# A change to a kernel

A Trainium2 kernel in Tile for eight cores. Each change is traced through the code before it is run; then its result is given, and at the end why.

## The inputs

From the reference program:

~~~python
kernel_name = 'mk_macaron_d1_jaxref_r4_59a0f5'
~~~

The reference program's inputs, by name, type and shape, before any split over the cores:

~~~text
L0_attn_x: bfloat16 [8, 1024, 256]
L0_attn_W: bfloat16 [256, 256]
L0_attn_k_norm_w: bfloat16 [16]
L0_attn_o_norm_w: bfloat16 [256]
L0_attn_o_norm_b: bfloat16 [256]
L0_attn_eta_raw: bfloat16 [16]
L0_attn_lam_logit: bfloat16 [16]
L0_ffn_wf: bfloat16 [256, 256]
L0_ffn_uf: bfloat16 [256, 256]
L0_ffn_bf: bfloat16 [256]
L0_ffn_wi: bfloat16 [256, 256]
L0_ffn_ui: bfloat16 [256, 256]
L0_ffn_bi: bfloat16 [256]
L0_ffn_wc: bfloat16 [256, 256]
L0_ffn_uc: bfloat16 [256, 256]
L0_ffn_bc: bfloat16 [256]
L0_ffn_wo: bfloat16 [256, 256]
L0_ffn_uo: bfloat16 [256, 256]
L0_ffn_bo: bfloat16 [256]
L0_ffn_in_c: bfloat16 [256]
~~~

## The kernel

This version passes the check below.

~~~python
import numpy as np
import ml_dtypes
import concourse.bass as bass
import concourse.tile as tile
from concourse import mybir
from concourse.libnrt import PhysicalAddress, get_dma_mask_from_physical, logical_to_physical_core_id
BF = mybir.dt.bfloat16
F32 = mybir.dt.float32
I32 = mybir.dt.int32
ALU = mybir.AluOpType
ACTF = mybir.ActivationFunctionType
GROUPS = [list(range(8))]
EPS_RMS = float(np.finfo(np.float32).eps)
def input_shard_spec():
    return {"L0_attn_x": (None, ("core_a", "core_b", "hbm"), None)}
def _consts():
    p = np.arange(128)
    bf, f, s, o = {}, {}, {}, {}
    bf["ident"] = np.eye(128)
    bf["neg"] = -np.eye(128)
    bf["m8"] = p[:, None] // 16 == np.arange(8)[None, :]
    bf["i32"] = p[:, None] % 32 == np.arange(32)[None, :]
    bf["s0"] = p[:, None] % 32 - 16 == np.arange(16)[None, :]
    bf["aug"] = (p[:, None] == np.arange(128)[None, :]) & (p[:, None] % 32 >= 16)
    f["m8"] = p[:, None] // 16 == np.arange(8)[None, :]
    f["m4"] = p[:, None] // 32 == np.arange(4)[None, :]
    f["h4"] = (p[:, None] // 16) % 4 == np.arange(4)[None, :]
    h = np.arange(16)
    s["ohbh"] = p[None, :] % 16 == h[:, None]
    s["oh4"] = p[None, :] // 32 == h[:, None] % 4
    s["hq"] = h[:, None] // 4 == np.arange(4)[None, :]
    s["id16"] = np.eye(16)
    s["ones"] = np.ones((16, 128))
    m = np.arange(33)
    j = p % 32
    to = np.zeros((33, 16, 128))
    for i in range(16):
        to[:, i, :] = (32 - m[:, None] == 16 + i - j[None, :]) & (j[None, :] < 16)
    o["to"] = to.reshape(33, 2048)
    o["e1"] = 32 - m[:, None] == j[None, :] + 1
    o["e2"] = 32 - m[:, None] == 31 - j[None, :]
    return bf, f, s, o
def _pack(d, dt):
    offs, arrs, o = {}, [], 0
    for k, v in d.items():
        offs[k] = (o, v.shape[1])
        arrs.append(v.astype(np.float32))
        o += v.shape[1]
    return np.ascontiguousarray(np.concatenate(arrs, 1).astype(dt)), offs
class K:
    pass
def kernel(tc, ins, outs):
    with tc.sbuf_pool(name="pers", bufs=1) as pp:
        _body(tc, tc.nc, pp, ins, outs)
def _body(tc, nc, pp, ins, outs):
    V, S, P, G = nc.vector, nc.scalar, nc.tensor, nc.gpsimd
    mm = nc.tensor.matmul
    packs = [_pack(d, t) for d, t in zip(_consts(), (ml_dtypes.bfloat16, np.float32, np.float32, ml_dtypes.bfloat16))]
    drams = [nc.inline_tensor(a, name=f"cst{i}") for i, (a, _) in enumerate(packs)]
    bg_aug = nc.inline_tensor(np.ascontiguousarray(np.tile(_consts()[0]["aug"], (1, 48)).astype(ml_dtypes.bfloat16)), name="bg_aug")
    bg_zero = nc.inline_tensor(np.zeros((1, 8192), ml_dtypes.bfloat16), name="bg_zero")
    ctile = [pp.tile(list(packs[i][0].shape), (BF, F32, F32)[i], name=f"cst{i}") for i in range(3)]
    def C(i, k):
        o, n = packs[i][1][k]
        return ctile[i][:, o:o + n]
    def copy(eng, out, in_, scale=None):
        if eng is S:
            return S.activation(out, in_, ACTF.Copy, **({} if scale is None else {"scale": scale}))
        if scale is None:
            return eng.tensor_copy(out, in_)
        return eng.tensor_scalar(out, in_, scale, None, op0=ALU.mult)
    late, xcp, pows = [], [], {}
    ylast, op_ = [], [None]
    def after(a, b, sync=False):
        tc.add_manual_dep(a.ins, b.ins.name, mybir.DependencyInfo(mybir.DependencyClass.Sync if sync else mybir.DependencyClass.NoSync, mybir.DependencyReason.DATA), reason="order")
    alt = [0]
    def evac(out, in_):
        alt[0] ^= 1
        copy(S if alt[0] else V, out, in_)
    x0 = pp.tile([128, 8, 256], BF, name="x0")
    X1 = pp.tile([128, 8, 256], BF, name="X1")
    x1b = pp.tile([128, 8, 256], BF, name="x1b")
    wT = {k: pp.tile([128, 2, 256], BF, name=f"T_{k}") for k in
          ("wi", "wc", "wf", "ui", "uc", "uf", "wo", "uo", "W")}
    nat = {}
    ident = C(0, "ident")
    tb = K()
    c0 = pp.tile([128, 2], BF, name="c0")
    TUr = pp.tile([128, 16 * 31], BF, name="TUr")
    TU = TUr[:, 15:495].rearrange("p (i j) -> p i j", j=30)[:, :, 0:16]
    TO = pp.tile([128, 16, 16], BF, name="TO")
    W1 = pp.tile([128, 16, 16], BF, name="W1")
    W2 = pp.tile([128, 16, 16], BF, name="W2")
    LAM = pp.tile([128, 4, 4, 16], BF, name="LAM")
    LAMP = pp.tile([128, 4, 32], BF, name="LAMP")
    onw = pp.tile([128, 256], BF, name="onw")
    onb = pp.tile([128, 256], BF, name="onb")
    rhs16 = pp.tile([128, 16], BF, name="rhs16")
    mw4 = pp.tile([128, 4], F32, name="mw4")
    bbc = pp.tile([128, 16], F32, name="bbc")
    epsr = pp.tile([128, 1], F32, name="epsr")
    nhalf = pp.tile([128, 8], F32, name="nhalf")
    dummy = pp.tile([128, 1], F32, name="dummy")
    OTbs = [pp.tile([128, 64, 8, 16], BF, name=f"OTb{h}") for h in range(2)]
    Ktms = [pp.tile([128, 4, 64, 16], BF, name=f"Ktm{h}") for h in range(2)]
    Mbs = [pp.tile([128, 48, 4, 32], BF, name=f"Mb{h}") for h in range(2)]
    Eb = pp.tile([128, 28, 4, 32], BF, name="Eb")
    Sall = pp.tile([128, 8, 64], BF, name="Sall")
    aug = C(0, "aug").rearrange("p (a y) -> p a y", a=4)[:, :, 16:32]
    xr_ = ins["L0_attn_x"][:, :, :].rearrange("b p d -> p b d")
    IN = {"W": "L0_attn_W"}
    def src(k):
        return ins[IN.get(k, "L0_ffn_" + k)]
    def rstd(pool, mv, eps, name, pw=True):
        n = mv.shape[1]
        if pw:
            r = pool.tile([128, 2, n], F32, name=f"r_{name}")
            G.tensor_scalar(r[:, 0], mv[:, :, 1], eps, None, op0=ALU.add)
            pows[name] = G.tensor_tensor(r[:, 1], r[:, 0], nhalf[:, 0:n], op=ALU.pow)
            return r[:, 1]
        t = pool.tile([128, 6, n], F32, name=f"rt_{name}")
        v, y, a, h, p, r = (t[:, k] for k in range(6))
        V.tensor_scalar(v, mv[:, :, 1], eps, None, op0=ALU.add)
        V.tensor_scalar(y.bitcast(I32), v.bitcast(I32), -0.5, float(0x5F3759DF), op0=ALU.mult, op1=ALU.add)
        for k in range(2):
            dst = h if k == 0 else r
            src_ = y if k == 0 else h
            V.tensor_tensor(a, src_, src_, op=ALU.mult)
            V.tensor_tensor(a, a, v, op=ALU.mult)
            V.tensor_scalar(a, a, -0.5, 1.5, op0=ALU.mult, op1=ALU.add)
            V.tensor_tensor(dst, a, src_, op=ALU.mult)
        return r
    def stats(pool, srcs, name):
        n = len(srcs)
        st = pool.tile([128, n, 6], F32, name=f"st_{name}")
        mv = pool.tile([128, n, 2], F32, name=f"mv_{name}")
        for k, a in enumerate(srcs):
            V.bn_stats(st[:, k, :], a)
            V.bn_aggr(mv[:, k, :], st[:, k, :])
        return mv
    natp = tc.sbuf_pool(name="nat", bufs=1)
    np_ = natp.__enter__()
    oh = np_.tile(list(packs[3][0].shape), BF, name="oh")
    def OH(k):
        o, n = packs[3][1][k]
        return oh[:, o:o + n]
    def loadw(k, eng):
        nat[k] = np_.tile([128, 2, 256], BF, name=f"n_{k}")
        eng.dma_start(out=nat[k][:], in_=src(k)[:, :].rearrange("(mc p) i -> p mc i", p=128))
    warm = np_.tile([128, 512], BF, name="warm")
    V.memset(warm[:], 0.0)
    hd = pp.tile([16, 3], BF, name="hd")
    cin = np_.tile([128, 2], BF, name="cin")
    nc.sync.dma_start(out=x0[:, 0:2, :], in_=xr_[:, 0:2, :])
    S.dma_start(out=ctile[0][:], in_=drams[0][:, :])
    for k in ("wi", "ui", "wc", "uc"):
        loadw(k, nc.sync)
    nc.sync.dma_start(out=x0[:, 2:4, :], in_=xr_[:, 2:4, :])
    for k in ("wf", "uf"):
        loadw(k, nc.sync)
    nc.sync.dma_start(out=x0[:, 4:8, :], in_=xr_[:, 4:8, :])
    for k in ("wo", "uo", "W"):
        loadw(k, nc.sync)
    V.memset(nhalf[:], -0.5)
    S.activation(dummy[:], nhalf[:, 0:1], ACTF.Sigmoid)
    V.memset(epsr[:], EPS_RMS)
    for w, bnm in (("wi", "bi"), ("wc", "bc"), ("wf", "bf"), ("wo", "bo")):
        G.dma_start(out=wT[w][127:128, 1, :], in_=ins["L0_ffn_" + bnm][:].unsqueeze(0))
    with nc.allow_non_contiguous_dma(reason="tiny"):
        G.dma_start(out=cin[:], in_=ins["L0_ffn_in_c"][:].rearrange("(m p) -> p m", p=128))
        for k, nm in enumerate(("L0_attn_lam_logit", "L0_attn_eta_raw", "L0_attn_k_norm_w")):
            G.dma_start(out=hd[:, k:k + 1], in_=ins[nm][:].unsqueeze(1))
    G.dma_start(out=ctile[2][:], in_=drams[2][:, :])
    G.dma_start(out=oh[:], in_=drams[3][:, :])
    G.dma_start(out=ctile[1][:], in_=drams[1][:, :])
    G.dma_start(out=onw[:], in_=ins["L0_attn_o_norm_w"][:].partition_broadcast(128))
    last_in = G.dma_start(out=onb[:], in_=ins["L0_attn_o_norm_b"][:].partition_broadcast(128))
    def backgrounds():
        for c in range(8):
            G.memset(OTbs[0][:, 8 * c:8 * c + 8].rearrange("p a b c -> p (a b c)").bitcast(F32), 0.0)
        for h in range(2):
            for c in range(4):
                G.memset(Ktms[h][:, c].rearrange("p b c -> p (b c)").bitcast(F32), 0.0)
        G.tensor_scalar(onw[:], onw[:], 2.0, None, op0=ALU.mult)
        G.tensor_scalar(onb[:], onb[:], 2.0, None, op0=ALU.mult)
        G.tensor_copy(Sall[:, 0, :].rearrange("p (g e) -> p g e", g=4), C(0, "s0").unsqueeze(1).to_broadcast([128, 4, 16]))
    for h in range(2):
        after(nc.sync.dma_start(out=Mbs[h][:].rearrange("p n a y -> p (n a y)"), in_=bg_aug[:, :]), last_in, True)
    nc.sync.dma_start(out=Eb[:].rearrange("p n a y -> p (n a y)"), in_=bg_aug[:, 0:28 * 128])
    nc.sync.dma_start(out=OTbs[1][:].rearrange("p a b c -> p (a b c)"), in_=bg_zero[:, :].flatten().partition_broadcast(128))
    def transpose_w(psp, k, eng, fold):
        ps = psp.tile([128, 512], F32, name="tp", tag="ps")
        for kc in range(2):
            for mc in range(2):
                o = ps[:, kc * 256 + mc * 128:kc * 256 + mc * 128 + 128]
                first = kc == 0 and mc == 0
                last = kc == 1 and mc == 1
                if fold:
                    mm(o, nat[k][:, mc, 255:256].to_broadcast([128, 128]), C(0, "neg"), start=first, stop=False)
                mm(o, nat[k][:, mc, kc * 128:kc * 128 + 128], ident, start=first and not fold, stop=last)
        if fold:
            copy(eng, wT[k][:, 0, :], ps[:, 0:256])
            copy(eng, wT[k][0:127, 1, :], ps[0:127, 256:512])
        else:
            copy(eng, wT[k][:].rearrange("p a b -> p (a b)"), ps[:])
    tbl = {}
    def tables_a(psp):
        t = pp.tile([16, 8], F32, name="hv")
        lam, oml, b = t[:, 0:1], t[:, 1:2], t[:, 3:4]
        S.activation(lam, hd[:, 0:1], ACTF.Sigmoid)
        S.activation(oml, hd[:, 0:1], ACTF.Sigmoid, scale=-1.0)
        S.activation(t[:, 2:3], hd[:, 1:2], ACTF.Tanh)
        G.tensor_tensor(b, oml, t[:, 2:3], op=ALU.mult)
        G.tensor_scalar(b, b, 1.0 / 16.0, None, op0=ALU.mult)
        G.tensor_tensor(t[:, 4:5], hd[:, 2:3], hd[:, 2:3], op=ALU.mult)
        Pd = pp.tile([16, 33], F32, name="Pd")
        sq = pp.tile([16, 6], F32, name="sq")
        G.memset(Pd[:, 32:33], 1.0)
        G.tensor_copy(Pd[:, 31:32], lam)
        G.tensor_copy(sq[:, 0:1], lam)
        for k in range(1, 6):
            G.tensor_tensor(sq[:, k:k + 1], sq[:, k - 1:k], sq[:, k - 1:k], op=ALU.mult)
            n = 1 << k
            w = min(n, 33 - n)
            G.tensor_scalar(Pd[:, 33 - n - w:33 - n], Pd[:, 33 - w:33], sq[:, k:k + 1], None, op0=ALU.mult)
        rh = pp.tile([16, 96], F32, name="rh")
        G.tensor_copy(rh[:, 0:16], C(2, "id16"))
        G.tensor_scalar(rh[:, 16:32], C(2, "id16"), b, None, op0=ALU.mult)
        G.tensor_scalar(rh[:, 32:48], C(2, "id16"), t[:, 4:5], None, op0=ALU.mult)
        G.tensor_scalar(rh[:, 48:63], Pd[:, 17:32], b, None, op0=ALU.mult)
        G.tensor_scalar(rh[:, 64:68], C(2, "hq"), Pd[:, 0:1], None, op0=ALU.mult)
        G.tensor_copy(rh[:, 63:64], t[:, 4:5])
        Vp = pp.tile([128, 31], BF, name="Vp")
        G.memset(Vp[:], 0.0)
        G.tensor_scalar(rhs16[:, 0:8], C(0, "m8"), 1.0 / 16.0, None, op0=ALU.mult)
        tbl.update(t=t, Pd=Pd, rh=rh, Vp=Vp)
    def tables_b(psp):
        t, Pd, rh, Vp = (tbl[k] for k in ("t", "Pd", "rh", "Vp"))
        ps = psp.tile([128, 512], F32, name="tp", tag="ps")
        mm(ps[0:33, 0:32], Pd[:], rh[:, 0:32], start=True, stop=True)
        mm(ps[:, 32:64], C(2, "ones"), rh[:, 16:48], start=True, stop=True)
        mm(ps[:, 64:80], C(2, "ohbh"), rh[:, 48:64], start=True, stop=True)
        mm(ps[:, 80:84], C(2, "oh4"), rh[:, 64:68], start=True, stop=True)
        PT = pp.tile([33, 32], BF, name="PT")
        hb = pp.tile([128, 52], F32, name="hb")
        S.activation(PT[:], ps[0:33, 0:32], ACTF.Copy)
        S.activation(hb[:], ps[:, 32:84], ACTF.Copy)
        w2row, vv, w2col, l32 = hb[:, 16:32], hb[:, 32:47], hb[:, 47:48], hb[:, 48:52]
        ps2 = psp.tile([128, 512], F32, name="tp", tag="ps")
        for i in range(16):
            mm(ps2[:, i * 16:i * 16 + 16], OH("to")[:, i * 128:i * 128 + 128], PT[:, 16:32], start=True, stop=True)
        mm(ps2[:, 256:272], OH("e1"), PT[:, 0:16], start=True, stop=True)
        mm(ps2[:, 272:288], OH("e2"), PT[:, 16:32], start=True, stop=True)
        S.activation(TO[:], ps2[:, 0:256].rearrange("p (i h) -> p i h", i=16), ACTF.Copy)
        e12 = pp.tile([128, 2, 16], F32, name="e12")
        S.activation(e12[:], ps2[:, 256:288].rearrange("p (a h) -> p a h", a=2), ACTF.Copy)
        S.activation(Vp[:, 0:15], vv, ACTF.Copy)
        S.activation(TUr[:].rearrange("p (i j) -> p i j", j=31), Vp[:].unsqueeze(1).to_broadcast([128, 16, 31]), ACTF.Copy)
        tbl.update(hb=hb, e12=e12)
    def tables_c():
        hb, e12 = tbl["hb"], tbl["e12"]
        w2row, w2col, l32 = hb[:, 16:32], hb[:, 47:48], hb[:, 48:52]
        ops = [G.tensor_scalar(rhs16[:, 8:16], C(0, "m8"), w2col, None, op0=ALU.mult),
               G.tensor_scalar(mw4[:], C(1, "h4"), w2col, None, op0=ALU.mult),
               G.tensor_copy(bbc[:], hb[:, 0:16]),
               G.tensor_copy(W1[:], e12[:, 0, :].unsqueeze(2).to_broadcast([128, 16, 16])),
               G.tensor_tensor(W2[:], e12[:, 1, :].unsqueeze(2).to_broadcast([128, 16, 16]),
                               w2row.unsqueeze(1).to_broadcast([128, 16, 16]), op=ALU.mult)]
        for hq in range(4):
            ops.append(G.tensor_scalar(LAM[:, hq], C(0, "i32")[:, 0:16].unsqueeze(1).to_broadcast([128, 4, 16]), l32[:, hq:hq + 1], None, op0=ALU.mult))
        ops.append(G.tensor_copy(LAMP[:, :, 0:16], LAM[:, :, 0, :]))
        ops.append(G.tensor_copy(LAMP[:, :, 16:32], C(0, "i32")[:, 16:32].unsqueeze(1).to_broadcast([128, 4, 16])))
        for k, op in enumerate(ops):
            after(op, pows["a1" if k < 2 else "a3"])
    XG = (("wi", "ui", 0), ("wf", "uf", 1), ("wc", "uc", 2))
    def ffn(ph, stages, early, hooks, finish):
        with tc.sbuf_pool(name=f"f{ph}", bufs=1) as sp, tc.sbuf_pool(name=f"g{ph}", bufs=2) as wk, \
                tc.psum_pool(name=f"pg{ph}", bufs=1) as pg, tc.psum_pool(name=f"ph{ph}", bufs=4) as php:
            xn = sp.tile([128, 8, 256], BF, name="xn")
            xT = sp.tile([128, 8, 2, 128], BF, name="xT")
            cfin = sp.tile([128, 2, 128], BF, name="cfin")
            early_ops = [V.memset(xn[:, :, 255:256], 1.0)]
            def tr(b):
                ps = php.tile([128, 512], F32, name="tr", tag="ps")
                for kc in range(2):
                    mm(ps[:, kc * 128:kc * 128 + 128], xn[:, b, kc * 128:kc * 128 + 128], ident, start=True, stop=True)
                return S.activation(xT[:, b].rearrange("p k q -> p (k q)"), ps[:, 0:256], ACTF.Copy)
            def warmup(n, t, dep=None):
                wps = pg.tile([128, 512], F32, name="warm", tag="pc1")
                for k in range(n):
                    op = mm(wps[:], t[:, 0:128], t, start=True, stop=True)
                    if dep is not None:
                        after(op, dep)
            gc = []
            def gc0():
                for s in range(2):
                    g = wk.tile([128, 256], BF, name="gc", tag=f"gc{s}")
                    early_ops.append(V.tensor_copy(g[:, 128:256].rearrange("p (a b) -> p a b", a=2), c0[:].unsqueeze(2).to_broadcast([128, 2, 64])))
                    gc.append(g)
            if ph == 1:
                warmup(6, warm[:])
            else:
                gc0()
            st = stages(xn, sp, php, lambda n: warmup(n, wT["W"][:].rearrange("p a b -> p (a b)")))
            next(st)
            if early is not None:
                early(php)
            next(st)
            xcp.append(tr(0))
            if ph == 1:
                gc0()
            next(st)
            xcp.append(tr(1))
            next(st)
            hp = []
            def hpart(q):
                ps = php.tile([128, 512], F32, name="h", tag="ps")
                for e in range(2):
                    for kc in range(2):
                        mm(ps[:, e * 256:e * 256 + 256], xT[:, 2 * q + e, kc, :], wT["wo"][:, kc, :],
                           start=(e == 0 and kc == 0), stop=False)
                hp.append(ps)
            for t in range(8):
                for s in range(2):
                    pf = pg.tile([128, 256], F32, name="pf", tag=f"pf{s}")
                    pc = pg.tile([128, 128], F32, name="pc", tag=f"pc{s}")
                    def part(which, r):
                        for w, u, g in (XG[2], XG[0], XG[1]):
                            for mc in range(2):
                                o = pc[:, mc * 64:mc * 64 + 64] if g == 2 else pf[:, g * 128 + mc * 64:g * 128 + mc * 64 + 64]
                                for kc in range(2):
                                    st = which == 0 and g != 1 and mc == 0 and kc == 0
                                    en = which == 1 and g != 0 and mc == 1 and kc == 1
                                    mm(o, wT[(w, u)[which]][:, kc, mc * 128:mc * 128 + 128], r(kc), start=st, stop=en)
                    part(0, lambda kc: xT[:, t, kc, s * 64:s * 64 + 64])
                    part(1, lambda kc: gc[s][:, 128 + kc * 64:192 + kc * 64])
                    sg = wk.tile([128, 256], BF, name="sg", tag=f"sg{s}")
                    S.activation(gc[s][:, 0:128], pc[:], ACTF.Tanh)
                    S.activation(sg[:], pf[:], ACTF.Sigmoid)
                    pr = wk.tile([128, 256], BF, name="pr", tag=f"pr{s}")
                    V.tensor_tensor(pr[:], sg[:], gc[s][:], op=ALU.mult)
                    if t < 7:
                        g = wk.tile([128, 256], BF, name="gc", tag=f"gc{s}")
                        V.tensor_tensor(g[:, 128:256], pr[:, 0:128], pr[:, 128:256], op=ALU.add)
                        gc[s] = g
                    else:
                        V.tensor_tensor(cfin[:, :, s * 64:s * 64 + 64], pr[:, 0:128].rearrange("p (a b) -> p a b", a=2),
                                        pr[:, 128:256].rearrange("p (a b) -> p a b", a=2), op=ALU.add)
                    if ph == 2:
                        next(st, None)
                if t + 2 < 8:
                    tr(t + 2)
                if ph == 1:
                    next(st, None)
                if t in hooks:
                    hooks[t](php)
                if t >= 6:
                    hpart(2 * t - 12)
                    hpart(2 * t - 11)
            for q in range(4):
                for kc in range(2):
                    mm(hp[q][:], cfin[:, kc, :], wT["uo"][:, kc, :].unsqueeze(1).to_broadcast([128, 2, 256]),
                       start=False, stop=(kc == 1))
                hh = sp.tile([128, 512], BF, name=f"hh{q}")
                S.activation(hh[:], hp[q][:], ACTF.Tanh)
                finish(q, hh)
            if 8 in hooks:
                hooks[8](php)
    xno = []
    def stages1(xn, sp, php, _):
        def prep(bs):
            n = f"l{bs[0]}"
            mv = stats(sp, [x0[:, b, :] for b in bs], n)
            r = rstd(sp, mv, 1e-5, n, bs[0] > 2)
            for k, b in enumerate(bs):
                xno.append(V.tensor_scalar(xn[:, b, 0:255], x0[:, b, 0:255], mv[:, k, 0:1], r[:, k:k + 1], op0=ALU.subtract, op1=ALU.mult))
        prep([0, 1])
        prep([2, 3])
        yield
        yield
        yield
        prep([4, 5, 6, 7])
        yield
    def early(psp):
        for n, (k, fold) in enumerate((("wi", 1), ("ui", 0), ("wc", 1), ("uc", 0), ("wf", 1), ("uf", 0))):
            transpose_w(psp, k, V if k in ("ui", "uc") else S, fold)
        V.tensor_copy(c0[:], cin[:])
    def hook_x1b(psp):
        for b in range(0, 8, 2):
            after(V.tensor_scalar(x1b[:, b:b + 2], x0[:, b:b + 2], 2.0, None, op0=ALU.mult), xno[-1])
    def hook(*fs):
        return lambda p: [f(p) for f in fs]
    hooks1 = {0: hook(tables_a, lambda p: backgrounds()), 1: lambda p: transpose_w(p, "wo", S, 1), 2: lambda p: transpose_w(p, "uo", S, 0),
              3: lambda p: transpose_w(p, "W", S, 0), 5: hook_x1b, 8: tables_b}
    lnA = []
    def fin1(q, hh):
        o = slice(2 * q, 2 * q + 2)
        V.tensor_tensor(X1[:, o, :].rearrange("p a b -> p (a b)"), hh[:], x1b[:, o, :].rearrange("p a b -> p (a b)"), op=ALU.add)
        mv = stats(pp, [X1[:, b, :] for b in (2 * q, 2 * q + 1)], f"a{q}")
        lnA.append((mv, rstd(pp, mv, 4e-5, f"a{q}")))
    ffn(1, stages1, early, hooks1, fin1)
    S.activation(dummy[:], X1[:, 7, 0:1], ACTF.Sqrt, bias=epsr[:], scale=0.0)
    natp.__exit__(None, None, None)
    tailp = tc.sbuf_pool(name="tail", bufs=1)
    tl = tailp.__enter__()
    HT = tl.tile([128, 32, 128], BF, name="HT")
    pay = tl.tile([128, 8, 64], BF, name="pay")
    Er = tl.tile([128, 8, 64], BF, name="Er")
    Sin = tl.tile([128, 8, 64], BF, name="Sin")
    def masked(out, in_, m, eng=None):
        return copy(eng or V, out, in_, m)
    tables_c()
    payop = []
    fn, pools = [None, None], {}
    def half(hb, sp, wk, ps_):
        bs = slice(4 * hb, 4 * hb + 4)
        n = f"{hb}"
        def T_(shape, name, tag=None, dt=BF):
            return sp.tile(shape, dt, name=name + n, tag=(tag or name) + n)
        def bank(name, tag="ap"):
            if "q" in pools:
                return pools["q"].tile([128, 512], F32, name=name + n, tag=tag, bufs={"ap": 4, "tn": 2, "ch": 2}[tag])
            return ps_.tile([128, 512], F32, name=name + n, tag="ps")
        OTb, Ktm, Mb = OTbs[hb], Ktms[hb], Mbs[hb]
        xn = T_([128, 4, 256], "axn")
        for k in range(4):
            mv, r = lnA[2 * hb + k // 2]
            V.tensor_scalar(xn[:, k, :], X1[:, 4 * hb + k, :], mv[:, k % 2, 0:1], r[:, k % 2:k % 2 + 1], op0=ALU.subtract, op1=ALU.mult)
        yield
        xT = T_([128, 4, 2, 128], "axT")
        sq = T_([128, 4, 2, 128], "asq", tag="asq")
        xps = []
        for k2 in range(2):
            ps = bank("xt")
            for k in range(2):
                for kc in range(2):
                    mm(ps[:, (k * 2 + kc) * 128:(k * 2 + kc) * 128 + 128], xn[:, 2 * k2 + k, kc * 128:kc * 128 + 128], ident, start=True, stop=True)
            S.activation(sq[:, 2 * k2:2 * k2 + 2].rearrange("p a b c -> p (a b c)"), ps[:], ACTF.Square)
            xps.append(ps)
        pss = bank("ss")
        for k in range(8):
            mm(pss[:, k * 16:k * 16 + 16], sq[:, k // 2, k % 2, :], rhs16[:], start=True, stop=True)
        sv = pss[:, 0:128].rearrange("p (k a h) -> p k a h", k=8, a=2)
        sk = T_([128, 8, 8], "sk", dt=F32)
        rk = T_([128, 64], "rk")
        kk = T_([128, 8, 8], "kk", dt=F32)
        S.activation(sk[:], sv[:, :, 0, :], ACTF.Sqrt, bias=epsr[:])
        skops = S.activation(kk[:], sv[:, :, 1, :], ACTF.Copy)
        with nc.allow_low_precision(reason="k is rounded to bf16 anyway, F uses the same factor"):
            V.reciprocal(rk[:], sk[:].rearrange("p a b -> p (a b)"))
        for k2 in range(2):
            after(S.activation(xT[:, 2 * k2:2 * k2 + 2].rearrange("p a b c -> p (a b c)"), xps[k2][:], ACTF.Copy), skops)
        kp = T_([128, 64, 16], "kp")
        kpf = kp[:].rearrange("p (b h) d -> p b (h d)", b=4)
        KT = T_([128, 8, 128], "KT")
        Db = T_([128, 64, 8, 16], "Db")
        KTm = Db[:].rearrange("p a b c -> p (a b c)")[:, 0:4096].rearrange("p (a k q) -> p a k q", a=4, k=8)
        for k2 in range(2):
            pr = slice(32 * k2, 32 * k2 + 32)
            V.tensor_tensor(kp[:, pr], xn[:, 2 * k2:2 * k2 + 2].rearrange("p b (h d) -> p (b h) d", d=16),
                            rk[:, pr].unsqueeze(2).to_broadcast([128, 32, 16]), op=ALU.mult)
            ps = bank("kt")
            for k in range(2):
                for kc in range(2):
                    mm(ps[:, (k * 2 + kc) * 128:(k * 2 + kc) * 128 + 128], kpf[:, 2 * k2 + k, kc * 128:kc * 128 + 128], ident, start=True, stop=True)
            copy(S, KT[:, 4 * k2:4 * k2 + 4].rearrange("p a b -> p (a b)"), ps[:])
            for a in range(4):
                masked(KTm[:, a, 4 * k2:4 * k2 + 4], KT[:, 4 * k2:4 * k2 + 4], mw4[:, a:a + 1], (V, S, V, V)[a])
        yield
        NG = T_([128, 32, 64], "NG")
        dmau = ()
        for g in range(2):
            gp = [bank("gr") for _ in range(2)]
            for a in range(4):
                for c in range(4):
                    for q in range(2):
                        s = slice(64 * q, 64 * q + 64)
                        mm(gp[q][32 * c:32 * c + 32, a * 128:a * 128 + 128], KT[s, 4 * g + a, 32 * c:32 * c + 32],
                           KTm[s, :, 4 * g + a, 32 * c:32 * c + 32], start=True, stop=True)
            for q in range(2):
                out = NG[:].rearrange("k i (g a q e) -> k g q a e i", g=2, a=4, q=2)[:, g, q]
                src_ = gp[q][:].rearrange("k (a e i) -> k a e i", a=4, e=4)
                copy((S, V)[q], out, src_)
        if dmau:
            nc.sync.dma_start(out=Db[:].rearrange("p a b c -> p (a b c)"), in_=bg_zero[:, :].flatten().partition_broadcast(128))
        yield
        T = T_([128, 16, 16, 4], "T", tag="KT")
        idv = ident.rearrange("k (a c h j) -> k a h c j", a=2, c=2, h=2)
        for ig in range(2):
            ps = bank("un")
            pv = ps[:].rearrange("p (i u j) -> p i u j", i=8, u=4)
            for k in range(8):
                for hf in range(2):
                    for c2 in range(2):
                        mm(pv[64 * c2:64 * c2 + 64, k, 2 * hf:2 * hf + 2], NG[:, 16 * hf + ig * 8 + k, :], idv[:, c2, hf], start=True, stop=True)
            V.tensor_tensor(T[:, ig * 8:ig * 8 + 8].rearrange("p i j u -> p i u j"), pv,
                            TU[:, ig * 8:ig * 8 + 8].unsqueeze(2).to_broadcast([128, 8, 4, 16]), op=ALU.mult)
        V.memset(T[:].rearrange("p i j u -> p (i j) u")[:, 0:256:17, :], 1.0)
        yield
        OT = T_([128, 64, 16], "OT", tag="asq")
        G.tensor_tensor(OT[:].rearrange("k (b h) i -> k b h i", b=4), NG[:, 16:32].rearrange("k i (b h) -> k b h i", b=4),
                        TO[:].rearrange("k i h -> k h i").unsqueeze(1).to_broadcast([128, 4, 16, 16]), op=ALU.mult)
        for c in range(4):
            nc.sync.dma_start(out=OTb[32 * c:32 * c + 16, :, 2 * c + 1, :], in_=OT[32 * c:32 * c + 16])
        R = T_([128, 64, 32], "R")
        Kt = T_([128, 64, 16], "Kt")
        w1 = W1[:].unsqueeze(1).to_broadcast([128, 4, 16, 16])
        w2 = W2[:].unsqueeze(1).to_broadcast([128, 4, 16, 16])
        kp4 = kp[:].rearrange("p (b h) d -> p b h d", b=4)
        G.tensor_tensor(R[:].rearrange("p (b h) e -> p b h e", b=4)[:, :, :, 0:16], kp4, w1, op=ALU.mult)
        late.append(G.tensor_tensor(Kt[:].rearrange("p (b h) d -> p b h d", b=4), kp4, w2, op=ALU.mult))
        for c in range(4):
            q = slice(32 * c, 32 * c + 32)
            nc.sync.dma_start(out=Ktm[q, c], in_=Kt[q])
        F = T_([128, 64], "F", dt=F32)
        G.tensor_copy(F[:].rearrange("p (a b) -> p a b", a=8), kk[:])
        for f in (rk, rk):
            G.tensor_tensor(F[:], F[:], f[:], op=ALU.mult)
        G.tensor_tensor(F[:].rearrange("p (b h) -> p b h", b=4), F[:].rearrange("p (b h) -> p b h", b=4),
                        bbc[:].unsqueeze(1).to_broadcast([128, 4, 16]), op=ALU.mult)
        G.tensor_scalar(F[:], F[:], 1.0, None, op0=ALU.add)
        for k2 in range(2):
            ps = bank("st")
            for k in range(2):
                for kc in range(2):
                    mm(ps[:, k * 256:k * 256 + 256], xT[:, 2 * k2 + k, kc, :], wT["W"][:, kc, :],
                       start=(k == 0 and kc == 0), stop=(k == 1 and kc == 1))
            rop = S.activation(R[:, 32 * k2:32 * k2 + 32, 16:32], ps[:].rearrange("p (h d) -> p h d", d=16), ACTF.Copy)
        if hb == 1:
            S.activation(dummy[:], sk[:, 0, 0:1], ACTF.Sigmoid)
        yield
        for k in range(1, 15):
            ni, nj = 15 - k, k
            tmp = wk.tile([128, 256], BF, name="tmp", tag="tmp" + n)
            tv = tmp[:, 0:ni * nj * 4].rearrange("p (i j u) -> p i j u", i=ni, j=nj)
            V.tensor_tensor(tv, T[:, k + 1:16, k, :].unsqueeze(2).to_broadcast([128, ni, nj, 4]),
                            T[:, k, 0:k, :].unsqueeze(1).to_broadcast([128, ni, nj, 4]), op=ALU.mult)
            yield
            V.tensor_tensor(T[:, k + 1:16, 0:k, :], T[:, k + 1:16, 0:k, :], tv, op=ALU.add)
            yield
        tq = T_([128, 16, 2, 2, 16], "tq", tag="axn")
        Dd = T_([128, 64, 16], "Dd", tag="axT")
        def tqc():
            for c1 in range(2):
                copy((S, V)[c1], tq[:, :, c1], T[:].rearrange("p i j (h c) -> p i c h j", c=2)[:, :, c1])
        def bk(ig):
            ps = bank("bk")
            for k in range(8):
                for c2 in range(2):
                    s = slice(64 * c2, 64 * c2 + 64)
                    mm(ps[s, k * 64:k * 64 + 64], tq[s, ig * 8 + k].rearrange("p c h j -> p (c h j)"), ident[s, s], start=True, stop=True)
            copy(S, Dd[:, :, ig * 8:ig * 8 + 8].rearrange("p q i -> p i q"), ps[:].rearrange("p (i q) -> p i q", i=8))
        def dm(u, hs, eng):
            masked(Db[:, hs, u, :], Dd[:, hs], C(1, "m8")[:, u:u + 1], eng)
        H = T_([128, 64, 32], "H", tag="NG")
        HF = R
        MT = T_([128, 4, 16, 16], "MT", tag="kp")
        Zs, Vs = {}, {}
        Dl = Db[:].rearrange("k p u i -> k p (u i)")
        Ol = OTb[:].rearrange("k p u i -> k p (u i)")
        def apply(lhs, rhs, k):
            ps = bank("ap")
            for p in range(16):
                mm(ps[:, p * 32:p * 32 + 32], lhs[:, 16 * k + p], rhs(p), start=True, stop=True)
            return ps[:].rearrange("p (a b) -> p a b", b=32)
        def a1(k):
            z = apply(Dl, lambda p: R[:, 16 * k + p, :], k)
            Zs[k] = wk.tile([128, 16, 32], BF, name="Zs", tag="Zs" + n)
            copy(S, Zs[k][:], z)
        def a2(k):
            z = apply(Ol, lambda p: Zs[k][:, p, :], k)
            Vs[k] = wk.tile([128, 16, 32], BF, name="Vs", tag="Vs" + n)
            V.tensor_tensor(Vs[k][:], z, R[:, 16 * k:16 * k + 16, :], op=ALU.add)
        def a3(k):
            z = apply(Dl, lambda p: Vs[k][:, p, :], k)
            copy(S, H[:, 16 * k:16 * k + 16, :], z)
            G.tensor_tensor(HF[:, 16 * k:16 * k + 16, :], H[:, 16 * k:16 * k + 16, :],
                            F[:, 16 * k:16 * k + 16].unsqueeze(2).to_broadcast([128, 16, 32]), op=ALU.mult)
        tr_ps = {}
        def trans(k):
            if k % 2 == 0:
                tr_ps[0] = bank("tn", "tn")
                mm(tr_ps[0][:], ident, LAM[:].rearrange("p a b c -> p (a b c)").unsqueeze(1).to_broadcast([128, 2, 256]), start=True, stop=False)
            ps = tr_ps[0]
            for p in range(16):
                r, g = p % 4, (k % 2) * 4 + p // 4
                mm(ps[32 * r:32 * r + 32, g * 64:g * 64 + 64], H[:, 16 * k + p, :], Ktm[:, :, 16 * k + p, :],
                   start=False, stop=(k % 2 == 1 and p >= 12))
            if k % 2 == 1:
                g0 = (k // 2) * 8
                copy(V, MT[:, :, g0:g0 + 8, :], ps[:].rearrange("p (g c y) -> p c g y", g=8, c=4))
        Ml = Mb[:].rearrange("p n a y -> p n (a y)")
        Mc = Mb[:].rearrange("p (c g) a y -> p c g a y", c=3)
        Pc = [None] + [T_([128, 16, 64], f"P{c}", tag=("KT", "axn", "axT")[c])[:, :, 0:32] for c in range(3)]
        PbT = Db[:].rearrange("p a b c -> p (a b c)").rearrange("p (c g a y) -> p c g a y", c=4, g=16, a=4)
        pform = hb == 1
        def chain(gh):
            gs = slice(8 * gh, 8 * gh + 8)
            if pform:
                ps = bank("p0", "ch")
                mm(ps[:, 0:256], ident, LAMP[:].rearrange("p a b -> p (a b)").unsqueeze(1).to_broadcast([128, 2, 128]), start=True, stop=False)
                for k in (2 * gh, 2 * gh + 1):
                    for p in range(16):
                        r, g = p % 4, (k % 2) * 4 + p // 4
                        mm(ps[32 * r:32 * r + 16, g * 32:g * 32 + 32], Ktm[:, 0, 16 * k + p, :], H[:, 16 * k + p, :],
                           start=False, stop=(k % 2 == 1 and p >= 12))
                copy(S, Pc[1][:, gs], ps[:, 0:256].rearrange("p (g y) -> p g y", g=8))
                yield
            for cs in ([slice(1, 2), slice(2, 3)] if hb and gh else [slice(int(pform), 3)]):
                for a in range(4):
                    masked(Mc[:, cs, gs, a, 0:16], MT[:, cs, gs, :], C(1, "m4")[:, a:a + 1], (V, V, V if hb and gh else S, V)[a])
            yield
            for c in range(pform, 3):
                ps = bank("ch", "ch")
                for g in range(8):
                    mm(ps[:, g * 32:g * 32 + 32], Ml[:, c * 16 + 8 * gh + g], C(0, "i32") if c == 0 else Pc[c][:, 8 * gh + g, :], start=True, stop=True)
                copy(S, Pc[c + 1][:, gs], ps[:, 0:256].rearrange("p (g y) -> p g y", g=8))
                yield
            for a in range(4):
                masked(PbT[:, 2, gs, a, :], Pc[3][:, gs], C(1, "m4")[:, a:a + 1], (V, S, V, V)[a])
            yield
            ps = bank("py", "ch")
            for g in range(8):
                mm(ps[:, g * 16:g * 16 + 16], PbT[:, 2, 8 * gh + g].rearrange("p a y -> p (a y)"), MT[:, 3, 8 * gh + g, :], start=True, stop=True)
            yield
            payop.append(V.tensor_copy(pay[:, 4 * hb + 2 * gh:4 * hb + 2 * gh + 2, :].rearrange("p b e -> p (b e)"), ps[:, 0:128]))
            yield
        def ht(g4):
            ps = bank("ht")
            for k in range(4):
                g = g4 * 4 + k
                mm(ps[:, k * 128:k * 128 + 128], HF[:, 4 * g:4 * g + 4, :].rearrange("p a b -> p (a b)"), ident, start=True, stop=True)
            copy(S, HT[:, 16 * hb + 4 * g4:16 * hb + 4 * g4 + 4, :].rearrange("p g t -> p (g t)"), ps[:])
        def hm(c, a, eng):
            return masked(PbT[:, c - 1, :, a, :], Pc[c], C(1, "m4")[:, a:a + 1], eng)
        def hh(c):
            ps = bank("hh")
            q = slice(32 * c, 32 * c + 32)
            for g in range(16):
                op = mm(ps[:, g * 32:g * 32 + 32], PbT[:, c - 1, g].rearrange("p a y -> p (a y)"), HT[:, 16 * hb + g, q], start=True, stop=True)
                if g == 0:
                    first = op
            copy(S, HT[:, 16 * hb:16 * hb + 16, q], ps[:].rearrange("p (g t) -> p g t", g=16))
            return first
        fn[hb] = dict(tq=tqc, bk=bk, dm=dm, a1=a1, a2=a2, a3=a3, trans=trans, chain=chain, ht=ht, hm=hm, hh=hh)
        yield
    ET = mybir.EngineType
    with tc.sbuf_pool(name="att", bufs=1) as sp, tc.sbuf_pool(name="atw", bufs=2) as wk:
        with tc.psum_pool(name="aps0", bufs=4) as pa0, tc.psum_pool(name="aps1", bufs=4) as pa1:
            gens = [half(0, sp, wk, pa0), half(1, sp, wk, pa1)]
            def run(seq):
                for k in seq:
                    next(gens[k])
            run((0, 1, 0, 0, 1, 0, 1, 0))
            with tc.manual_schedule(engines={ET.PE, ET.Activation, ET.DVE}):
                run([0, 0] * 3 + [1, 1])
        pqp = tc.psum_pool(name="apq", bufs=1)
        pq = pools["q"] = pqp.__enter__()
        with tc.manual_schedule(engines={ET.PE, ET.Activation, ET.DVE}):
            run([0, 1] * 22)
            run((0,))
            f0 = fn[0]
            f0["tq"]()
            f0["bk"](0)
            f0["bk"](1)
            run([1] * 7)
            f1 = fn[1]
            lo, hi, al = slice(0, 32), slice(32, 64), slice(0, 64)
            f1["tq"]()
            for u in range(8):
                f0["dm"](u, lo, (V, V, S, V, V, S, V, V)[u])
            ch = [(f0, 0), (f0, 1), (f0, 2), (f0, 3), (f1, 0), (f1, 1), (f1, 2), (f1, 3)]
            def st(nm, i):
                if 0 <= i < 8:
                    ch[i][0][nm](ch[i][1])
            st("a1", 0)
            for u in range(8):
                f0["dm"](u, hi, (V, V, S, V, V, S, V, V)[u])
            f1["bk"](0)
            f1["bk"](1)
            dm1 = list(range(8))
            act = []
            for i in range(0, 11):
                st("a1", i + 1)
                st("a2", i)
                if i < 3:
                    for _ in range(3):
                        if dm1:
                            f1["dm"](dm1.pop(0), al, V)
                for k in {8: (0,), 9: (1, 2), 10: (3,)}.get(i, ()):
                    f0["ht"](k)
                st("a3", i - 1)
                st("trans", i - 2)
                for g in act:
                    next(g, None)
                if i in (3, 5, 7, 9):
                    f = ch[i - 2][0]
                    act.append(f["chain"](((i - 3) // 2) % 2))
                    next(act[-1])
            more = True
            while more:
                more = False
                for g in act[::-1]:
                    more |= next(g, 0) is None
            for a in range(4):
                f0["hm"](1, a, G)
            for a in range(4):
                f1["hm"](2, a, G)
        cctx = tc.collective(replica_groups=GROUPS, shared_outs=[Er[:], Sin[:]], sems=2)
        cc = cctx.__enter__()
        inc = cc.remote_dma_broadcast_einops(Er[:], pay[:], remote_sem=cc.sems[0], rearrange="R p S f -> S p R f")
        cc.wait_inc(cc.sems[0], inc, acquire=[Er[:]])
        for b in range(8):
            op = G.tensor_tensor(x1b[:, b, :], X1[:, b, :], onb[:], op=ALU.add)
            after(op, late[0])
        def emask(lo, hi):
            for a in range(4):
                masked(Eb[:, 4 * lo:4 * hi, a, 0:16], Er[:, lo:hi, :].rearrange("p q (g y) -> p (q g) y", g=4), C(1, "m4")[:, a:a + 1])
        with tc.manual_schedule(engines={ET.PE, ET.Activation, ET.DVE}):
            pf = pq.tile([128, 512], F32, name="pf", tag="ch", bufs=2)
            after(f0["hh"](3), payop[3])
            f1["ht"](0)
            for a in range(4):
                op = f0["hm"](2, a, V)
                if a == 0:
                    after(op, payop[3])
            f1["ht"](1)
            emask(0, 1)
            slots = [lambda: f1["ht"](2), lambda: f1["ht"](3), lambda: f0["hh"](2), lambda: f0["hh"](1), lambda: f1["hh"](3), lambda: f1["hh"](1), lambda: f1["hh"](2)]
            for q in range(7):
                ps = pf[:, 64 * q:64 * q + 64]
                for g in range(4):
                    mm(ps[:, g * 16:g * 16 + 16], Eb[:, q * 4 + g].rearrange("p a y -> p (a y)"), Sall[:, q, g * 16:g * 16 + 16], start=True, stop=True)
                copy(V, Sall[:, q + 1, :], ps[:, 0:64])
                if q < 3:
                    emask(2 * q + 1, 2 * q + 3)
                else:
                    f1["hm"](1, q - 3, V)
                if q < 6:
                    slots[q]()
        inc = cc.remote_dma_broadcast_einops(Sin[:], Sall[:], remote_sem=cc.sems[1], rearrange="R p S f -> S p R f")
        slots[6]()
        cc.wait_inc(cc.sems[1], inc, acquire=[Sin[:]])
        pqp.__exit__(None, None, None)
        cctx.__exit__(None, None, None)
    gatp = tc.sbuf_pool(name="gat", bufs=1)
    gp = gatp.__enter__()
    x2 = gp.tile([128, 8, 256], BF, name="x2")
    Sb = Eb[:].rearrange("p n a y -> p (n a y)")[:, 0:2048].rearrange("p (n a e) -> p n a e", n=32, a=4)
    every = [gp.tile([128, 8, 512], BF, name=f"every{q}") for q in range(4)]
    sbop = []
    for a in (1, 0, 2, 3):
        sbop[:] = [masked(Sb[:, :, a, :], Sin[:].rearrange("p b (g e) -> p (b g) e", g=4), C(1, "m4")[:, a:a + 1], (V, S, V, V)[a])]
    ypsum = {}
    def stages2(xn, sp, php, warm):
        yns, ybs, rn = {}, {}, {}
        def ymm(q):
            ybs[q] = php.tile([128, 512], F32, name="y", tag="ps")
            for e in range(2):
                for hq in range(4):
                    g = (2 * q + e) * 4 + hq
                    ylast.append(mm(ybs[q][:, e * 256 + hq * 64:e * 256 + hq * 64 + 64], HT[:, g, :],
                                    Sb[:, g].rearrange("p a e -> p (a e)"), start=True, stop=True))
        def yv(b):
            return ybs[b // 2][:, (b % 2) * 256:(b % 2) * 256 + 256]
        def pa(bs, dep=None):
            n, b0 = len(bs), bs[0]
            r, nm = rn[min(b0, 4)]
            k0 = max(0, b0 - 4)
            yn = yns[b0] = sp.tile([128, n, 256], BF, name=f"yn{b0}")
            for k in range(n):
                op = S.activation(yn[:, k, :], yv(bs[k]), ACTF.Identity, bias=nm[:, k0 + k:k0 + k + 1], scale=r[:, k0 + k:k0 + k + 1])
                if dep is not None:
                    after(op, dep)
        zr = {}
        def onw_(bs, eng):
            eng.tensor_tensor(yns[bs[0]][:], yns[bs[0]][:], onw[:].unsqueeze(1).to_broadcast([128, len(bs), 256]), op=ALU.mult)
        def add_(bs):
            bsl = slice(bs[0], bs[0] + len(bs))
            V.tensor_tensor(x2[:, bsl, :], yns[bs[0]][:], x1b[:, bsl, :], op=ALU.add)
        def zbn(bs, k):
            if k == 0:
                zr[bs[0]] = [sp.tile([128, len(bs), 6], F32, name=f"zs{bs[0]}"), sp.tile([128, len(bs), 2], F32, name=f"zm{bs[0]}")]
            V.bn_stats(zr[bs[0]][0][:, k, :], x2[:, bs[k], :])
        def zag(bs):
            st_, mv = zr[bs[0]]
            for k in range(len(bs)):
                V.bn_aggr(mv[:, k, :], st_[:, k, :])
            zr[bs[0]].append(rstd(sp, mv, 4e-5, f"z{bs[0]}"))
        ys = {}
        def ybn(b):
            ys[b] = sp.tile([128, 6], F32, name=f"ys{b}")
            V.bn_stats(ys[b][:], yv(b))
        def yag(bs):
            n, b0 = len(bs), bs[0]
            mv = sp.tile([128, n, 2], F32, name=f"ym{b0}")
            for k, b in enumerate(bs):
                V.bn_aggr(mv[:, k, :], ys[b][:])
            rn[b0] = (rstd(sp, mv, 1e-5, f"y{b0}"), sp.tile([128, n], F32, name=f"nm{b0}"), mv)
        def ynm(b0):
            r, nm, mv = rn[b0]
            V.scalar_tensor_tensor(nm[:], mv[:, :, 0], -1.0, r, op0=ALU.mult, op1=ALU.mult)
            rn[b0] = (r, nm)
        sw = {}
        def asum(bs):
            n, b0 = len(bs), bs[0]
            sm = sp.tile([128, 2, n], F32, name=f"sm{b0}")
            w = sp.tile([128, 4, n], F32, name=f"sw{b0}")
            sw[b0] = (sm, w)
            for k, b in enumerate(bs):
                jk = sp.tile([128, 256], BF, name="junk", tag="junk")
                S.activation(jk[:], yv(b), ACTF.Identity, accum_out=sm[:, 0, k:k + 1])
                S.activation(jk[:], yv(b), ACTF.Square, accum_out=sm[:, 1, k:k + 1])
        def avar(b0):
            sm, w = sw[b0]
            n = w.shape[2]
            V.tensor_scalar(w[:, 0], sm[:, 0], -1.0 / 256.0, None, op0=ALU.mult)
            V.tensor_scalar(w[:, 1], sm[:, 1], 1.0 / 256.0, 1e-5, op0=ALU.mult, op1=ALU.add)
            V.tensor_tensor(w[:, 2], w[:, 0], w[:, 0], op=ALU.mult)
            V.tensor_tensor(w[:, 1], w[:, 1], w[:, 2], op=ALU.subtract)
            G.tensor_tensor(w[:, 3], w[:, 1], nhalf[:, 0:n], op=ALU.pow)
        def anm(b0):
            _, w = sw[b0]
            V.tensor_tensor(w[:, 2], w[:, 0], w[:, 3], op=ALU.mult)
            rn[b0] = (w[:, 3], w[:, 2])
        def xn_(bs, k):
            _, mv, r = zr[bs[0]]
            V.tensor_scalar(xn[:, bs[k], 0:255], x2[:, bs[k], 0:255], mv[:, k, 0:1], r[:, k:k + 1], op0=ALU.subtract, op1=ALU.mult)
        for q in range(4):
            ymm(q)
        warm(13)
        g0, g1, g2, g3 = [0, 1], [2, 3], [4, 5], [6, 7]
        asum(g1)
        ybn(0)
        ybn(1)
        yag(g0)
        ybn(4)
        ybn(5)
        ynm(0)
        pa(g0)
        ybn(6)
        avar(2)
        ybn(7)
        yag(g2 + g3)
        onw_(g0, V)
        add_(g0)
        anm(2)
        pa(g1)
        zbn(g0, 0)
        zbn(g0, 1)
        zag(g0)
        ynm(4)
        pa(g2)
        onw_(g1, V)
        add_(g1)
        xn_(g0, 0)
        xn_(g0, 1)
        yield
        zbn(g1, 0)
        zbn(g1, 1)
        zag(g1)
        onw_(g2, V)
        add_(g2)
        yield
        pa(g3)
        onw_(g3, G)
        yield
        xn_(g1, 0)
        xn_(g1, 1)
        yield
        zbn(g2, 0)
        yield
        zbn(g2, 1)
        zag(g2)
        yield
        add_(g3)
        yield
        xn_(g2, 0)
        yield
        xn_(g2, 1)
        yield
        zbn(g3, 0)
        yield
        zbn(g3, 1)
        zag(g3)
        yield
        yield
        xn_(g3, 0)
        yield
        xn_(g3, 1)
    xo = x0
    def fin2(q, hh):
        o = slice(2 * q, 2 * q + 2)
        V.tensor_tensor(hh[:], hh[:], x2[:, o, :].rearrange("p a b -> p (a b)"), op=ALU.add)
        V.tensor_scalar(xo[:, o, :].rearrange("p a b -> p (a b)"), hh[:], 0.5, None, op0=ALU.mult)
    def clear(q):
        def f(_):
            for k in range(4):
                G.memset(every[q][:, 2 * k:2 * k + 2].rearrange("p r f -> p (r f)").bitcast(F32), 0.0)
        return f
    with tc.manual_schedule(engines={ET.PE, ET.Activation, ET.DVE, ET.Pool}):
        ffn(2, stages2, None, {4 + q: clear(q) for q in range(4)}, fin2)
    xv = xo[:].rearrange("p (q e) d -> p q (e d)", q=4)
    with tc.collective(replica_groups=GROUPS, shared_outs=[e[:] for e in every], sems=4) as cc:
        for arm in tc.SwitchCoreId([mybir.EngineType.Pool], n=512):
            r = arm.logical % 8
            ps = arm.pa.phys
            p0 = logical_to_physical_core_id(arm.logical % 128 - r, arm.node_id_4, trn_type="TRN2")
            to, me = PhysicalAddress.from_phys(p0), PhysicalAddress.from_phys(ps)
            if r == 0:
                cc.wait_entry_barrier(synchronizes=[every[0][:]])
                continue
            reach = get_dma_mask_from_physical(ps % 128, p0 % 128)
            av = [e for e in range(16) if reach >> e & 1]
            mask = sum(1 << av[(4 * r + k) % len(av)] for k in range(4))
            for q in range(4):
                cc.remote_dma(every[q][:, r, :], xv[:, q], remote_sem=cc.sems[q], pid=to.pnc, routing_id=to.rid, dma_engine_mask=mask)
                for own in (0xffff, 0x0fff):
                    cc.remote_sem_update(cc.sems[q], pid=me.pnc, routing_id=me.rid, dma_engine_mask=own)
        for q in range(4):
            cc.wait_inc(cc.sems[q], 28, acquire=[every[q][:]])
    for q in range(4):
        ov = outs[0][2 * q:2 * q + 2, :, :].rearrange("b (r p) d -> p r b d", p=128)
        nc.sync.dma_start(out=ov[:, 0], in_=xv[:, q].rearrange("p (b d) -> p b d", b=2))
        for r in range(1, 8):
            (nc.sync, nc.scalar)[r % 2].dma_start(out=ov[:, r], in_=every[q][:, r, :].rearrange("p (b d) -> p b d", b=2))
    gatp.__exit__(None, None, None)
    tailp.__exit__(None, None, None)
~~~

## The check

Each version is built for the chip and then run in the instruction-level simulator with its race detector on. The run must end, and the outputs must be finite and agree with the reference within bounds. A version can fail by a data race, a semaphore race, a deadlock, NaN or inf, wrong values, a read of memory that it has not written, or a refusal by the build. The simulator fills memory that was never written with NaN and refuses most reads of bytes that still belong to an earlier tile. Tile gives a tile its slot at its first write; tiles of one tag take their slots in the order in which the code first writes them, while other ready work may be reordered; a deadlock over slots is found when the kernel is built.

## Change 1, to the kernel above

~~~diff
--- before.py
+++ after.py
@@ -588,7 +588,11 @@
                    start=False, stop=(k % 2 == 1 and p >= 12))
             if k % 2 == 1:
                 g0 = (k // 2) * 8
-                copy(V, MT[:, :, g0:g0 + 8, :], ps[:].rearrange("p (g c y) -> p c g y", g=8, c=4))
+                if hb and k == 3:
+                    copy(V, MT[:, 0:3, g0:g0 + 8, :], ps[:].rearrange("p (g c y) -> p c g y", g=8, c=4)[:, 0:3])
+                    copy(S, MT[:, 3:4, g0:g0 + 8, :], ps[:].rearrange("p (g c y) -> p c g y", g=8, c=4)[:, 3:4])
+                else:
+                    copy(V, MT[:, :, g0:g0 + 8, :], ps[:].rearrange("p (g c y) -> p c g y", g=8, c=4))
         Ml = Mb[:].rearrange("p n a y -> p n (a y)")
         Mc = Mb[:].rearrange("p (c g) a y -> p c g a y", c=3)
         Pc = [None] + [T_([128, 16, 64], f"P{c}", tag=("KT", "axn", "axT")[c])[:, :, 0:32] for c in range(3)]
@@ -629,8 +633,10 @@
             ps = bank("ht")
             for k in range(4):
                 g = g4 * 4 + k
-                mm(ps[:, k * 128:k * 128 + 128], HF[:, 4 * g:4 * g + 4, :].rearrange("p a b -> p (a b)"), ident, start=True, stop=True)
+                op = mm(ps[:, k * 128:k * 128 + 128], HF[:, 4 * g:4 * g + 4, :].rearrange("p a b -> p (a b)"), ident, start=True, stop=True)
+                first = op if k == 0 else first
             copy(S, HT[:, 16 * hb + 4 * g4:16 * hb + 4 * g4 + 4, :].rearrange("p g t -> p (g t)"), ps[:])
+            return first
         def hm(c, a, eng):
             return masked(PbT[:, c - 1, :, a, :], Pc[c], C(1, "m4")[:, a:a + 1], eng)
         def hh(c):
@@ -687,21 +693,23 @@
                     for _ in range(3):
                         if dm1:
                             f1["dm"](dm1.pop(0), al, V)
-                for k in {8: (0,), 9: (1, 2), 10: (3,)}.get(i, ()):
-                    f0["ht"](k)
                 st("a3", i - 1)
                 st("trans", i - 2)
-                for g in act:
+                for g in act[::-1]:
                     next(g, None)
+                if i > 7:
+                    f0["ht"](i - 8)
                 if i in (3, 5, 7, 9):
                     f = ch[i - 2][0]
                     act.append(f["chain"](((i - 3) // 2) % 2))
                     next(act[-1])
-            more = True
+            more, hm0 = True, [0, 1, 2, 3]
             while more:
                 more = False
                 for g in act[::-1]:
                     more |= next(g, 0) is None
+                if hm0:
+                    f0["hm"](2, hm0.pop(), V)
             for a in range(4):
                 f0["hm"](1, a, G)
             for a in range(4):
@@ -713,29 +721,27 @@
         for b in range(8):
             op = G.tensor_tensor(x1b[:, b, :], X1[:, b, :], onb[:], op=ALU.add)
             after(op, late[0])
-        def emask(lo, hi):
-            for a in range(4):
+        def emask(al, lo, hi):
+            for a in al:
                 masked(Eb[:, 4 * lo:4 * hi, a, 0:16], Er[:, lo:hi, :].rearrange("p q (g y) -> p (q g) y", g=4), C(1, "m4")[:, a:a + 1])
         with tc.manual_schedule(engines={ET.PE, ET.Activation, ET.DVE}):
             pf = pq.tile([128, 512], F32, name="pf", tag="ch", bufs=2)
-            after(f0["hh"](3), payop[3])
-            f1["ht"](0)
+            after(f0["ht"](3), payop[3])
+            f0["hh"](3)
             for a in range(4):
-                op = f0["hm"](2, a, V)
+                op = f1["hm"](1, a, V)
                 if a == 0:
                     after(op, payop[3])
-            f1["ht"](1)
-            emask(0, 1)
-            slots = [lambda: f1["ht"](2), lambda: f1["ht"](3), lambda: f0["hh"](2), lambda: f0["hh"](1), lambda: f1["hh"](3), lambda: f1["hh"](1), lambda: f1["hh"](2)]
+            f1["ht"](0)
+            emask(range(4), 0, 3)
+            slots = [lambda k=k: f1["ht"](k) for k in (1, 2, 3)] + [lambda: f0["hh"](2), lambda: f0["hh"](1), lambda: f1["hh"](3), lambda: (f1["hh"](1), f1["hh"](2))]
             for q in range(7):
                 ps = pf[:, 64 * q:64 * q + 64]
                 for g in range(4):
                     mm(ps[:, g * 16:g * 16 + 16], Eb[:, q * 4 + g].rearrange("p a y -> p (a y)"), Sall[:, q, g * 16:g * 16 + 16], start=True, stop=True)
                 copy(V, Sall[:, q + 1, :], ps[:, 0:64])
                 if q < 3:
-                    emask(2 * q + 1, 2 * q + 3)
-                else:
-                    f1["hm"](1, q - 3, V)
+                    emask(((0, 1), (2,), (3,))[q], 3, 7)
                 if q < 6:
                     slots[q]()
         inc = cc.remote_dma_broadcast_einops(Sin[:], Sall[:], remote_sem=cc.sems[1], rearrange="R p S f -> S p R f")
~~~

### Trace

1. The diff, hunk by hunk.
 - `trans`: for `hb and k == 3` the copy of the "tn" bank to `MT` splits, `c` 0:3 on V and `c` 3 on S.
 - `ht`: returns its first matmul.
 - Main loop: `f0["ht"]` moves behind the chains and drops to `ht(0..2)`; `act` is walked in reverse, which affects tag "ch" (2 banks). The tail loop gains `f0["hm"](2, hm0.pop(), V)`.
 - After the send: `ht(3)`, `hh(3)`, `f1["hm"](1, ·)`, `f1["ht"](0)`, `emask(range(4), 0, 3)`; a new slot list; `emask` for blocks 3 to 7 split by `a` over q = 0, 1, 2.

2. The `MT` split. At i = 9, `st("trans", 7)` runs f1's k = 3, so `g0 = 8`. V writes `MT[:, 0:3, 8:16, :]` and S writes `MT[:, 3:4, 8:16, :]`. The union is the old region and the two are disjoint. The PSUM view `p c g y` sliced `[:, 0:3]` and `[:, 3:4]` gives [128,3,8,16] and [128,1,8,16], matching the outputs. Both engines may read PSUM and write SBUF bf16.

3. Can V and S read that one bank together? The Trainium skill's PSUM page says two reading engines on one bank and quadrant also raise a collision. Both reads are of the single tile `ps`, and Tile serializes any same-bank pair of two engines within a tensor. The order is therefore enforced. The tile's release depends on both readers, and no further "tn" bank is requested after this last one.

4. Readers of `MT` for f1 gh = 1: the chain starts at i = 9 with `p0` (which reads H and `Ktm`), masks `MT` c 1 and 2 at i = 10, and reads `MT[:, 3, 8:16]` in `py` at tail trip 4. All follow both writes in the code, so the tracker gives them waits on V and on S.

5. Does the reversed walk over-hold tag "ch"? f0's generator has the steps masks, c0, c1, c2, PbT masks, py, payop. f1's has p0, masks, c1, c2, PbT masks, py, payop. Starts are f0g0 at 3, f0g1 at 5, f1g0 at 7, f1g1 at 9.
 - i = 6: f0g1 c0, then f0g0 c2; each is copied by S in the same step.
 - i = 8: f1g0 masks, f0g1 c2 (copied), f0g0 py (held across the yield).
 - i = 9: f1g0 c1 comes before f0g0's payop. It takes the bank of f0g1's c2, already copied; one is held and one is free. Then payop frees py, and f1g1's `p0` finds its bank.
 - i = 10: f1g1 masks, f1g0 c2, f0g1 py (held).
 - Tail 1: f1g1 c1 uses the other bank; f0g1 payop. Tail 2: f1g1 c2, f1g0 py. Tail 3: f1g0 payop. Tail 4: f1g1 py. Tail 5: f1g1 payop.
 At most one py is held whenever a new bank is asked for, and each bank's last reader precedes its reuse in the code. No slot cycle follows. `pf` later takes a bank whose payop is already issued.

6. `payop` order: f0g0 at i = 9, f0g1 at tail 1, f1g0 at tail 3, f1g1 at tail 5. Index 3 exists and is the last V copy. The edges go from it to `ht(3)`'s first PE matmul and to a V mask, both later in the code, so neither edge closes a loop.

7. `hm0`: trips yield at tail 1 to 5 and trip 6 ends, six trips for four pops, so all of a = 3, 2, 1, 0 run. `hm(2, a, V)` of f0 reads `Pc[2]`, all 16 groups. Its writers are c1 at i = 5 (groups 0:8) and i = 7 (groups 8:16), before tail 1. Is the target still in use? `PbT[:, 1]` is Db elements 2048 to 4096, which is `Dl[16:32]`; its last reader is `a3(1)` for f0, at i = 2. `PbT[:, 2]`, used by py and hh(3), starts at 4096 and is not touched.

8. `ht` moves. i = 8, 9, 10 give `ht(0)`, `ht(1)`, `ht(2)`, and `ht(3)` follows the send. HF of f0 is complete with `a3(3)` at i = 4. `hh(3)` reads `HT[:, 0:16, 96:128]` and comes after `ht(3)`, so groups 12 to 15 are written first. The "ap" banks are allocated, filled and copied within each call, so four suffice. In `ht`, `first = op if k == 0 else first` binds at k = 0.

9. The f1 transforms. `ht(0)` precedes the loop and `ht(1..3)` run in slots 0 to 2, with `k=k` bound. `f1["hh"](3)` is slot 5, after all four. `hh(1)` and `hh(2)` are in slot 6 after the broadcast call. `f1["hm"](1, a, V)` now runs for all four a before any `hh(1)`. In the old code the `hh(1)` in slot 5 preceded `hm(1, 3)` at q = 6; the new order puts every mask first, so that block is now right rather than stale. Its source `Pc[1]` is complete with `p0` at i = 9.

10. f0's `hh(2)` is slot 3, after `hm(2)`; `hh(1)` is slot 4, after the G masks `hm(1, a, G)`. f1's `hm(2, a, G)` precedes `hh(2)`. Each region has its writer earlier in the code, and cross-engine waits come from the tile access history.

11. `emask`. Blocks 0 to 2 (Eb 0:12) are masked for all four a before q = 0. Blocks 3 to 6 (Eb 12:28) get a = 0, 1 after q = 0, a = 2 after q = 1, a = 3 after q = 2. The q = 3 matmul reads Eb 12:16 after the third part. q = 0, 1, 2 read Eb 0:12. Coverage is 28 blocks by four a, the same as before. `Er` is read only after `wait_inc(..., acquire=[Er[:]])` names the whole tile.

12. Could V stall on `Er` ahead of what feeds the send? All `pay` copies are V operations issued before `emask`, and the four f1 masks ahead of it depend only on `Pc[1]`. The G masks that precede the collective on Pool read `Pc` copies made by S in tail trips. No operation before the send needs `Er`.

13. Slot 6 still runs before `pqp.__exit__`, with two "ap" banks used and copied in turn. The later `Sb` writes alias `Eb` in the same tile, so the WAR against the q loop's matmuls is tracked. No semaphore count changes.

14. Forecast: no fault met. The riskiest new access is the S read of the "tn" bank beside V's read. It closes because both go through the one tile `ps`, which Tile serializes. The next riskiest is the reversed "ch" order, where `payop` at i = 9 still comes before `p0` asks for its bank.

Verdict before the run: it passes the check (chance of passing: 88 in 100).

### Result

The version passed the check.

## Why change 1 passed

A near version read memory that it had not written, or went out of bounds:

~~~text
concourse.bass_interp.WorkerFailure: Worker process crashed during simulation: 1 (exit code 1), 2 (exit code 1), 3 (exit code 1), 4 (exit code 1), 5 (exit code 1), 6 (exit code 1), 7 (exit code 1), 8 (exit code 1)
Worker 1 raised RuntimeError: Attempt to read data for sbuf tensor HT_1073 (id: 141) accessed memory that's potentially conflicting with
- oh_138 (line 143, id: 44)
(The other workers' errors are in this exception's `raised`, and on stderr.)
~~~

From that version to this one:

~~~diff
--- before.py
+++ after.py
@@ -634,6 +634,8 @@
             for k in range(4):
                 g = g4 * 4 + k
-                mm(ps[:, k * 128:k * 128 + 128], HF[:, 4 * g:4 * g + 4, :].rearrange("p a b -> p (a b)"), ident, start=True, stop=True)
+                op = mm(ps[:, k * 128:k * 128 + 128], HF[:, 4 * g:4 * g + 4, :].rearrange("p a b -> p (a b)"), ident, start=True, stop=True)
+                first = op if k == 0 else first
             copy(S, HT[:, 16 * hb + 4 * g4:16 * hb + 4 * g4 + 4, :].rearrange("p g t -> p (g t)"), ps[:])
+            return first
         def hm(c, a, eng):
             return masked(PbT[:, c - 1, :, a, :], Pc[c], C(1, "m4")[:, a:a + 1], eng)
@@ -725,6 +727,6 @@
         with tc.manual_schedule(engines={ET.PE, ET.Activation, ET.DVE}):
             pf = pq.tile([128, 512], F32, name="pf", tag="ch", bufs=2)
-            after(f0["hh"](3), payop[3])
-            f0["ht"](3)
+            after(f0["ht"](3), payop[3])
+            f0["hh"](3)
             for a in range(4):
                 op = f1["hm"](1, a, V)
~~~

The easiest break was f0's last transform. The loop's `f0["ht"](i - 8)` runs only for i = 8, 9, 10, so it writes `HT` groups 0 to 11. Groups 12 to 15 come only from `f0["ht"](3)`, now after the send.

`f0["hh"](3)` reads `HT[:, 16 * hb + g, q]` for all g in `range(16)` and then overwrites that column slice. This version issues `after(f0["ht"](3), payop[3])` and then `f0["hh"](3)`, so the copy into groups 12 to 15 precedes the read and Tile adds the wait.

The near version has `after(f0["hh"](3), payop[3])` before `f0["ht"](3)`. Tile orders accesses as the code writes them, so nothing could make `hh(3)` wait for a later writer. Its message names `HT` against `oh`: `oh` lived in the closed "nat" pool, and `HT`, from the later "tail" pool, reuses those bytes. The reader is `hh(3)` at groups 12 to 15: in the near version every other read of `HT` follows its writers in the code. The refusal of an earlier tile's bytes is the checker's stated rule.

The starting kernel called `f0["ht"]` for all four blocks inside the loop, before its `hh(3)`. The new `return first` supplies the instruction that `after` needs.

The trace in hindsight. The forecast was right. Step 8 decided it: "`hh(3)` reads `HT[:, 0:16, 96:128]` and comes after `ht(3)`", although step 14 ranked the PSUM pair as riskiest.

Step 12 is false twice. "The G masks ... read `Pc` copies made by S in tail trips": f0's `Pc[1]` copies are at i = 4 and 6, f1's `Pc[2]` copies at i = 9 and tail 1, so just one of four is in the tail. "depend only on `Pc[1]`": they also overwrite `Db` bytes that f1's `a1(0)` and `a3(0)` read, and a = 0 carries the `payop[3]` edge.

The run settles the split `MT` copy and the "ch" order for the checker, not the chip. Step 9's stale mask in the starting kernel agrees with its printed order; this version removes it.

To carry over. When producer calls are moved out of a loop, list which blocks each remaining call writes, and check that every block is written, in code order, before the first consumer that reads all of them.
